# A change to a kernel

A Trainium2 kernel in raw Bass. Each change is traced through the code before it is run; then its result is given, and at the end why.

## The inputs

From the reference program:

~~~python
kernel_name = 'mk_adj_resnorm_d4_adj_256_d4dc5c'
~~~

The reference program's inputs, by name, type and shape:

~~~text
x: float32 [4096, 256]
adj: float32 [4096, 4096]
L0_gnn_Wqkv: float32 [256, 768]
L0_gnn_bqkv: float32 [768]
L0_gnn_Wout: float32 [256, 256]
L0_gnn_bout: float32 [256]
L0_gnn_graph_bias: float32 [1, 1, 1]
L1_gnn_W: float32 [256, 256]
L1_gnn_a: float32 [512]
L2_gnn_W: float32 [256, 256]
L2_gnn_b: float32 [256]
L3_gnn_W: float32 [256, 256]
~~~

## The kernel

This version passes the check below. Parts that the changes do not touch are left out, as marked.

~~~python
from contextlib import ExitStack
import concourse.bass as bass
from concourse import mybir
F32 = mybir.dt.float32
F32R = mybir.dt.float32r
ALU = mybir.AluOpType
ACT = mybir.ActivationFunctionType
AX = mybir.AxisListType
P = 128
N = 4096
D = 256
H = 4
HD = D // H
NT = N // P
DH = D // P
BANK = 512
SCALE = HD ** -0.5
# ... lines 18 to 21 left out
LOWEST = -3.0e38
def wait(eng, sem, value):
    if isinstance(value, int) and value <= 0:
        return
    eng.wait_ge(sem, value)
# ... lines 27 to 35 left out
    def __init__(self, nc, ctx, phase, cleared=None):
        self.nc, self.ctx, self.phase = nc, ctx, phase
        self.cleared = cleared
        self.semaphores = []
    def sb(self, name, shape, dtype=F32):
        return self.ctx.enter_context(self.nc.sbuf_tensor(f"{self.phase}_{name}", shape, dtype))
    def ps(self, name, shape=(P, BANK)):
        return self.ctx.enter_context(self.nc.psum_tensor(f"{self.phase}_{name}", list(shape), F32))
    def sem(self, name):
        if self.cleared:
            return self.cleared.pop()
        made = self.nc.alloc_semaphore(f"{self.phase}_{name}")
        self.semaphores.append(made)
        return made
def tiles_of(dram):
    return dram.rearrange("(k p) d -> p k d", p=P)
# ... lines 52 to 58 left out
        self.tiles = tiles
# ... lines 60 to 70 left out
        self.norm_done = space.sem("ln_norm_done")
    def constants(self, pool):
        pool.memset(self.minus_half[:], -0.5).then_inc(self.half_made, 1)
    def statistics(self, dve, y, turn):
        for t in range(self.tiles):
            dve.bn_stats(self.stats[:, t, :], y[:, t, :]).then_inc(self.stats_done, 1)
        wait_apart(dve, self.stats_done, self.tiles * (turn + 1), self.passed)
        for t in range(self.tiles):
            dve.bn_aggr(self.mean_var[:, t, :], self.stats[:, t, :]).then_inc(self.mean_done, 1)
        dve.wait_ge(self.mean_done, self.tiles * (turn + 1))
        dve.tensor_scalar(self.var_eps[:], self.mean_var[:, :, 1], EPS, None, ALU.add)\
           .then_inc(self.var_done, 1)
    def power(self, pool, turn):
        if isinstance(turn, int) and turn == 0:
            pool.wait_ge(self.half_made, 1)
        pool.wait_ge(self.var_done, turn + 1)
        pool.tensor_tensor(self.rstd[:], self.var_eps[:], self.minus_half[:], ALU.pow)\
            .then_inc(self.rstd_done, 1)
    def normalise(self, dve, y, turn):
        dve.wait_ge(self.rstd_done, turn + 1)
        for t in range(self.tiles):
            dve.tensor_scalar(y[:, t, :], y[:, t, :], self.mean_var[:, t, 0:1], self.rstd[:, t:t + 1],
                              ALU.subtract, ALU.mult).then_inc(self.norm_done, 1)
def layer0_keys_values(nc, x, Wqkv, bqkv, kT, v_heads, value_stored):
    CT = 4
    CN = CT * P
    CHUNKS = N // CN
    x_tiles = tiles_of(x)
    w_rows = tiles_of(Wqkv)
    with ExitStack() as ctx:
        sp = Space(nc, ctx, "kv")
        ident = sp.sb("ident", [P, P])
# ... lines 103 to 109 left out
        turn_bank = [sp.ps(f"turn{i}") for i in range(DH)]
# ... lines 111 to 122 left out
        block = ctx.enter_context(nc.Block())
# ... lines 124 to 150 left out
        def _(pool):
            make_identity(pool, ident, ident_made)
            with pool.Fori(0, CHUNKS // 2) as i:
                for k in range(2):
                    u = 2 * i + k
                    for b in range(2):
                        pool.wait_ge(value_out[b], CT // 2 * (u + 1))
                    for h in range(H):
                        pool.dma_start(v_heads[h, :, bass.ds(u * CT, CT), :],
                                       v_out[:, k, :, h * HD:(h + 1) * HD]).then_inc(value_stored[k], 16)
# ... lines 161 to 194 left out
            def body(i):
                for k in range(2):
                    u = 2 * i + k
                    wait(act, x_turned, DH * u + 1)
                    wait(act, value_made[k], CT * i)
                    act.activation(xT[:, k, 0, :], turn_bank[0][:], ACT.Copy).then_inc(xT_ready[0], 1)
                    for h in range(H):
                        wait(act, key_made, H * u + h + 1)
                        act.activation(kT[:, h, bass.ds(u * CN, CN)], key_bank[h % 2][:], ACT.Identity,
                                       bias=bk[:, h:h + 1]).then_inc(key_hi, 1)
# ... lines 205 to 226 left out
def layer0_attention(nc, x, adj, Wqkv, bqkv, Wout, bout, graph_bias, kT, v_heads, x1, x1_stored):
    CT = 2
    CN = CT * P
    CHUNKS = N // CN
    PIECE = 1024
    PIECES = N // PIECE
    BEATS = CT * PIECES
    GROUP = NT // BEATS
# ... lines 235 to 237 left out
    BP = 512
    BIAS_LOAD = 10
    BIAS_BEATS = (12, 14, 15, 17, 18, 20, 21, 23)
    UNITS = H * CHUNKS
    x_tiles, adj_tiles, x1_tiles, w_rows = tiles_of(x), tiles_of(adj), tiles_of(x1), tiles_of(Wqkv)
    with ExitStack() as ctx:
        sp = Space(nc, ctx, "at")
# ... lines 245 to 256 left out
        ident = sp.sb("ident", [P, P])
# ... lines 258 to 265 left out
        ln = LayerNorm(sp, CT)
        score_bank = sp.ps("score", (P, PIECE))
        turn_bank = [sp.ps(f"turn{i}", (P, GROUP * CN)) for i in range(2)]
# ... lines 269 to 271 left out
        const_loaded = sp.sem("const_loaded")
# ... lines 273 to 292 left out
        projected = sp.sem("projected")
        acc_start = sp.sem("acc_start")
        acc_ready = sp.sem("acc_ready")
        block = ctx.enter_context(nc.Block())
        CONST_LOADS = 2 * DH + 2 + 2 * H + 1 + 1
# ... lines 298 to 354 left out
        def _(pool):
            make_identity(pool, ident, ident_made)
            ln.constants(pool)
            def finish(c):
                ln.power(pool, c)
                pool.wait_ge(ln.norm_done, CT * (c + 1))
                pool.dma_start(x1_tiles[:, bass.ds(c * CT, CT), :], acc[:]).then_inc(x1_stored, 16)
            finish(0)
            with pool.Fori(1, CHUNKS) as c:
                finish(c)
        @block.tensor
        def _(pe):
# ... lines 367 to 417 left out
            def project(s, h):
                pe.wait_ge(oT_ready, s + 1)
                for t in range(CT):
                    last = pe.matmul(mixed_bank[:, t * D:(t + 1) * D], oT[:, t * P:(t + 1) * P], wo[:, h, :],
                                     start=True, stop=True)
                last.then_inc(projected, 1)
# ... lines 424 to 432 left out
            def body(c, last):
                for h, j, at in beats():
                    s = H * c + h
                    before = unit_after(c, h, -1)
                    has_before = not is_first(c, h)
# ... lines 438 to 462 left out
        def _(act):
# ... lines 464 to 474 left out
            def exponentials(c, h, i):
# ... lines 476 to 481 left out
                part = probs[:, k, t, pp * PIECE:(pp + 1) * PIECE]
# ... lines 483 to 497 left out
            def body(c, last):
                for h, j, at in beats():
                    s = H * c + h
                    has_before = not is_first(c, h)
# ... lines 502 to 513 left out
        def _(dve):
# ... lines 515 to 518 left out
            def make_bias(c, i):
                t, pp = piece_at(i)
                dve.wait_ge(adj_loaded[i], 16 * (c + 1))
                for b in range(HALVES):
                    n = HALVES * (BEATS * c + i) + b
                    part = bias[:, t, pp * PIECE + b * BP:pp * PIECE + (b + 1) * BP]
# ... lines 525 to 535 left out
            def read_scores(c, h, i):
# ... lines 537 to 544 left out
                at = slice(pp * PIECE, (pp + 1) * PIECE)
                wait_apart(dve, score_made, BEATS * u + i + 1, passed)
                dve.tensor_tensor_reduce(out=probs[:, k, t, at], in0=score_bank[:], in1=bias[:, t, at],
                                         scale=SCALE, scalar=LOWEST, op0=ALU.add, op1=ALU.max,
# ... lines 549 to 583 left out
            def body(c, last):
                for h, j, at in beats():
                    s = H * c + h
                    before = unit_after(c, h, -1)
                    has_before = not is_first(c, h)
# ... lines 589 to 606 left out
            final = UNITS - 1
# ... lines 608 to 612 left out
def layer1_values(nc, x1, W, a, wh_hi, wh_lo, minus_src, dst_row, cleared):
    CT = 4
    CN = CT * P
    CHUNKS = N // CN
    x_tiles, w_rows = tiles_of(x1), tiles_of(W)
    with ExitStack() as ctx:
        sp = Space(nc, ctx, "wh", cleared)
        ident = sp.sb("ident", [P, P])
# ... lines 621 to 628 left out
        turn_bank = [sp.ps(f"turn{i}") for i in range(DH)]
# ... lines 630 to 637 left out
        hi_ready = sp.sem("hi_ready")
# ... lines 639 to 643 left out
        block = ctx.enter_context(nc.Block())
        @block.sync
        def _(sync):
# ... lines 647 to 659 left out
        def _(pool):
            make_identity(pool, ident, ident_made)
        @block.tensor
        def _(pe):
# ... lines 664 to 692 left out
        def _(act):
            def body(i):
                for k in range(2):
                    u = 2 * i + k
                    wait(act, x_turned, DH * u + 1)
                    wait(act, wh_made[k], CT * i)
                    act.activation(xT[:, k, 0, :], turn_bank[0][:], ACT.Copy).then_inc(xT_ready[0], 1)
                    for t in range(CT):
                        wait(act, wh_made[k], CT * i + t + 1)
                        act.activation(wh_hi[:, bass.ds((u * CT + t) * D, D)], wh_bank[t % 2][:, 0:D], ACT.Copy)\
                           .then_inc(hi_ready, 1)
                    wait(act, row_made, u + 1)
                    act.activation(dst_row[:, bass.ds(u * CN, CN)], row_bank[:], ACT.Copy).then_inc(row_ready, 1)
            first_and_rest(act, CHUNKS // 2, body)
        @block.vector
        def _(dve):
            dve.wait_ge(weights_loaded, 48)
            def body(i):
                for k in range(2):
# ... lines 712 to 717 left out
                    for t in range(CT):
                        wait(dve, hi_ready, CT * u + t + 1)
                        bank = wh_bank[t % 2][:, 0:D]
# ... lines 721 to 726 left out
                        at = bass.ds((u * CT + t) * D, D)
# ... lines 728 to 734 left out
                    for t in range(CT):
                        dve.tensor_copy(dst_wide[:, t, :], dst[:, t:t + 1].to_broadcast([P, P])).then_inc(wide_ready, 1)
            first_and_rest(dve, CHUNKS // 2, body)
class Aggregator:
    CT = 4
    CN = CT * P
    CHUNKS = N // CN
    STEPS = NT
    RING = 4
    LAG = 3
    def __init__(self, space, values_hi, values_lo, ident):
        self.values_hi, self.values_lo, self.ident = values_hi, values_lo, ident
        self.hi = space.sb("hi", [P, self.RING, self.CN], F32R)
        self.lo = space.sb("lo", [P, self.RING, self.CN], F32R)
        self.outT = space.sb("outT", [P, DH, self.CN])
        self.turn_bank = [space.ps(f"turn{i}") for i in range(self.RING)]
        self.out_bank = [space.ps(f"out{i}") for i in range(DH)]
        self.turned = space.sem("turned")
        self.hi_ready = space.sem("hi_ready")
        self.lo_ready = space.sem("lo_ready")
        self.multiplied = space.sem("multiplied")
        self.outT_ready = [space.sem(f"outT_ready{i}") for i in range(DH)]
    def turn(self, pe, c, step, weights):
        g, slot = self.STEPS * c + step, step % self.RING
        wait(pe, self.lo_ready, g - self.RING + 1)
        for t, block in enumerate(weights):
            last = pe.transpose(self.turn_bank[slot][:, t * P:(t + 1) * P], block, self.ident[:])
        last.then_inc(self.turned, 1)
    def multiply(self, pe, c, step, m):
        slot = step % self.RING
        pe.wait_ge(self.lo_ready, self.STEPS * c + step + 1)
        for half in range(DH):
            if step == 0:
                wait(pe, self.outT_ready[half], c)
            at = slice(m * D + half * P, m * D + (half + 1) * P)
            first, final = step == 0, step == self.STEPS - 1
            pe.matmul(self.out_bank[half][:], self.values_hi[:, at], self.hi[:, slot, :], start=first, stop=False)
            pe.matmul(self.out_bank[half][:], self.values_hi[:, at], self.lo[:, slot, :], start=False, stop=False)
            last = pe.matmul(self.out_bank[half][:], self.values_lo[:, at], self.hi[:, slot, :],
                             start=False, stop=final)
        last.then_inc(self.multiplied, 1)
    def read_hi(self, act, c, step):
        g, slot = self.STEPS * c + step, step % self.RING
        act.wait_ge(self.turned, g + 1)
        wait(act, self.multiplied, g - self.RING + 1)
        act.activation(self.hi[:, slot, :], self.turn_bank[slot][:], ACT.Copy).then_inc(self.hi_ready, 1)
    def read_lo(self, dve, c, step):
        g, slot = self.STEPS * c + step, step % self.RING
        dve.wait_ge(self.hi_ready, g + 1)
        dve.tensor_tensor(self.lo[:, slot, :], self.turn_bank[slot][:], self.hi[:, slot, :].bitcast(F32),
                          ALU.subtract).then_inc(self.lo_ready, 1)
    def keep_out(self, eng, copy, half, c, out_used):
        eng.wait_ge(self.multiplied, self.STEPS * (c + 1))
        wait(eng, out_used, c)
        copy(self.outT[:, half, :], self.out_bank[half][:]).then_inc(self.outT_ready[half], 1)
def paired_chunks(eng, body):
    pairs = Aggregator.CHUNKS // 2
    body(0, False)
    with eng.Fori(1, pairs - 1) as i:
        body(i, False)
    body(pairs - 1, True)
def layer1_attention(nc, x1, adj, wh_hi, wh_lo, minus_src, dst_row, inv_deg2, inv_deg3, x2, x2_stored, cleared):
    CT, CN, CHUNKS, STEPS, LAG = Aggregator.CT, Aggregator.CN, Aggregator.CHUNKS, Aggregator.STEPS, Aggregator.LAG
    UNITS = 4
# ... lines 799 to 803 left out
    TURN_SLOTS = ((2, 3, 0, 1), (2, 3, 4, 5))
    LOAD_SLOTS = ((0, 1, 2, 3), (4, 5, 2, 3))
    adj_tiles, x1_tiles, x2_tiles = tiles_of(adj), tiles_of(x1), tiles_of(x2)
    with ExitStack() as ctx:
        sp = Space(nc, ctx, "ga", cleared)
        unit = sp.sb("unit", [P, SLOTS, CT, UC])
        ident = sp.sb("ident", [P, P])
# ... lines 811 to 826 left out
        ag = Aggregator(sp, wh_hi, wh_lo, ident)
        ln = LayerNorm(sp, CT)
# ... lines 829 to 848 left out
        y_loaded = sp.sem("y_loaded")
        out_back = sp.sem("out_back")
        y_ready = sp.sem("y_ready")
        block = ctx.enter_context(nc.Block())
# ... lines 853 to 860 left out
        def mask(eng, c, i, k, n, t, masked, edges, passed, items):
            slot = LOAD_SLOTS[k][n]
            q = quarter(k, slot)
            at = items.index((n, t))
            wait_apart(eng, row_added, ITEMS * c + CT * n + t + 1, passed)
            eng.tensor_scalar(unit[:, slot, t, :], unit[:, slot, t, :], 0.0, NO_EDGE, ALU.is_le, ALU.mult)\
               .then_inc(masked, 1)
            wait_apart(eng, masked, len(items) * c + at + 1, passed)
            corner = k * CN + t * P
            part = unit[:, slot, t, corner:corner + P]
            eng.tensor_tensor(part, part, off_diag[:, bass.ds(q - i + UNITS - 1, 1), :].rearrange("p o m -> p (o m)"),
                              ALU.mult).then_inc(edges, 1)
        @block.sync
        def _(sync):
            def load(i, k, n):
                c = 2 * i + k
                slot = LOAD_SLOTS[k][n]
                if slot in (2, 3):
                    wait_apart(sync, ag.turned, STEPS * (c - 1) + US * (slot - 1), passed_sync)
                else:
                    wait_apart(sync, ag.turned, STEPS * (c - 1), passed_sync)
                q = quarter(k, slot)
                sync.dma_start(unit[:, slot, :, :], adj_tiles[:, bass.ds(c * CT, CT), q * UC:(q + 1) * UC])\
                    .then_inc(adj_loaded[slot], 16)
            for n in range(UNITS):
                load(0, 0, n)
            def body(i, last):
                for k in range(2):
                    c = 2 * i + k
                    nxt = following(i, k)
                    more = not (last and k == 1)
                    if more:
                        for n in range(UNITS - 1):
                            load(*nxt, n)
                    wait(sync, x2_stored, 16 * c)
                    sync.dma_start(y[:], x1_tiles[:, bass.ds(c * CT, CT), :]).then_inc(y_loaded, 16)
                    if more:
                        load(*nxt, UNITS - 1)
# ... lines 899 to 901 left out
        def _(pool):
# ... lines 903 to 907 left out
            pool.tensor_scalar(off_diag[:, UNITS - 1, :], ident[:], -1.0, 1.0, ALU.mult, ALU.add).then_inc(off_made, 1)
            pool.wait_ge(off_made, 2)
            pool.wait_ge(ln.half_made, 1)
            def degrees(c):
                pool.wait_ge(row_steps, 2 * c + 2)
                pool.tensor_tensor(inv_safe[:], row_safe[:], ln.minus_half[:], ALU.pow).then_inc(degree_power, 1)
# ... lines 914 to 922 left out
            def finish(c):
                ln.power(pool, c)
                pool.wait_ge(ln.norm_done, CT * (c + 1))
                pool.dma_start(x2_tiles[:, bass.ds(c * CT, CT), :], y[:]).then_inc(x2_stored, 16)
# ... lines 927 to 929 left out
            def body(i, last):
                for k in range(2):
                    c = 2 * i + k
                    if not (isinstance(c, int) and c == 0):
                        finish(c - 1)
                    if not (last and k == 1):
                        for n in range(UNITS - 1):
                            masks(*following(i, k), n)
                        degrees(c + 1)
# ... lines 939 to 941 left out
        def _(pe):
# ... lines 943 to 945 left out
            def back(c):
                for half in range(DH):
                    pe.wait_ge(ag.outT_ready[half], c + 1)
                wait(pe, y_ready, c)
                for t in range(CT):
                    for half in range(DH):
                        at = t % 2 * D + half * P
# ... lines 953 to 955 left out
            def body(i, last):
                for k in range(2):
                    c = 2 * i + k
                    has_before = not (isinstance(c, int) and c == 0)
                    for step in range(STEPS):
                        n, col = step // US, step % US * P
                        slot = TURN_SLOTS[k][n]
# ... lines 963 to 976 left out
        def _(act):
            def add_rows(i, k, n, t):
                c = 2 * i + k
                slot = LOAD_SLOTS[k][n]
                if t == 0:
                    act.wait_ge(adj_loaded[slot], load_times(k)[slot](i))
                if n == 0 and t == 0:
                    wait(act, row_summed, c)
                part = unit[:, slot, t, :]
                act.activation(part, part, ACT.Copy, accum_out=row_part[:, t, n:n + 1]).then_inc(row_added, 1)
            def exponentials(i, k, n, t):
# ... lines 988 to 992 left out
                part = unit[:, TURN_SLOTS[k][n], t, :]
                act.activation(part, part, ACT.Exp, bias=shift[:, t:t + 1], scale=1.0 - SLOPE,
                               accum_out=sum_part[:, t, n:n + 1]).then_inc(weight_ready, 1)
            def copy(out, in_):
                return act.activation(out, in_, ACT.Copy)
# ... lines 998 to 1002 left out
            def body(i, last):
                for k in range(2):
                    c = 2 * i + k
                    more = not (last and k == 1)
                    has_before = not (isinstance(c, int) and c == 0)
# ... lines 1008 to 1022 left out
            paired_chunks(act, body)
            ag.keep_out(act, copy, 0, CHUNKS - 1, out_back)
        @block.vector
        def _(dve):
            dve.wait_ge(off_made, 2)
            def start_rows(c):
                wait(dve, logit_ready, ITEMS * c)
                dve.tensor_copy(minus_s[:], minus_src[:, bass.ds(c * CT, CT)]).then_inc(minus_s_ready, 1)
            def masks(i, k, n, t):
                mask(dve, 2 * i + k, i, k, n, t, masked_dve, edges_dve, passed_dve, DVE_ITEMS)
            def read_max(i, k, n, t):
                c = 2 * i + k
                slot = LOAD_SLOTS[k][n]
                q = quarter(k, slot)
# ... lines 1037 to 1040 left out
                part = unit[:, slot, t, :]
                dve.tensor_tensor_reduce(out=part, in0=dst_row[:, q * UC:(q + 1) * UC], in1=part, scale=0.25,
                                         scalar=2 * NO_EDGE, op0=ALU.add, op1=ALU.max,
                                         accum_out=max_part[:, t, n:n + 1]).then_inc(max_read, 1)
            def make_shift(c):
# ... lines 1046 to 1049 left out
                dve.scalar_tensor_tensor(out=max_sum[:], in0=max_dst[:], scalar=4.0, in1=minus_s[:],
                                         op0=ALU.mult, op1=ALU.subtract).then_inc(max_steps, 1)
                dve.wait_ge(max_steps, 3 * c + 2)
                dve.scalar_tensor_tensor(out=max_leaky[:], in0=max_sum[:], scalar=SLOPE, in1=max_sum[:],
                                         op0=ALU.mult, op1=ALU.max).then_inc(max_steps, 1)
                dve.wait_ge(max_steps, 3 * c + 3)
                dve.scalar_tensor_tensor(out=shift[:], in0=minus_s[:], scalar=-1.0, in1=max_leaky[:],
                                         op0=ALU.mult, op1=ALU.subtract).then_inc(shift_ready, 1)
            def logits(i, k, n, t):
                slot = TURN_SLOTS[k][n]
                q = quarter(k, slot)
                part = unit[:, slot, t, :]
                dve.scalar_tensor_tensor(out=part, in0=dst_row[:, q * UC:(q + 1) * UC], scalar=minus_s[:, t:t + 1],
                                         in1=part, op0=ALU.max, op1=ALU.add).then_inc(logit_ready, 1)
            def add_row_parts(c):
# ... lines 1065 to 1067 left out
                dve.tensor_reduce(row_sum[:], row_part[:], AX.X, ALU.add).then_inc(row_summed, 1)
# ... lines 1069 to 1071 left out
                dve.tensor_tensor(row_safe[:], row_sum[:], no_row[:], ALU.add).then_inc(row_steps, 1)
            def invert_sums(c):
                dve.wait_ge(weight_ready, ITEMS * (c + 1))
                wait(dve, y_ready, c)
                dve.tensor_reduce(sum_all[:], sum_part[:], AX.X, ALU.add).then_inc(sum_ready, 1)
                dve.wait_ge(sum_ready, c + 1)
                dve.reciprocal(inv_sum[:], sum_all[:]).then_inc(inv_ready, 1)
            def add_out(c):
                dve.wait_ge(out_back, c + 1)
                dve.wait_ge(y_loaded, 16 * (c + 1))
                dve.wait_ge(inv_ready, c + 1)
                for t in range(CT):
                    last = dve.scalar_tensor_tensor(out=y[:, t, :], in0=back_bank[t // 2][:, t % 2 * D:(t % 2 + 1) * D],
                                                    scalar=inv_sum[:, t:t + 1], in1=y[:, t, :],
                                                    op0=ALU.mult, op1=ALU.add)
                last.then_inc(y_ready, 1)
                dve.wait_ge(y_ready, c + 1)
                ln.statistics(dve, y, c)
# ... lines 1090 to 1092 left out
            for n in range(UNITS):
# ... lines 1094 to 1104 left out
            def body(i, last):
                for k in range(2):
                    c = 2 * i + k
                    more = not (last and k == 1)
                    has_before = not (isinstance(c, int) and c == 0)
                    nxt = following(i, k)
                    for step in range(STEPS):
                        ag.read_lo(dve, c, step)
                        if step == 2 and has_before:
                            ag.keep_out(dve, dve.tensor_copy, 1, c - 1, out_back)
# ... lines 1115 to 1117 left out
                                logits(i, k, 1 + item // CT, item % CT)
                        if step == 7 and has_before:
                            add_out(c - 1)
                        if step == 12:
                            if has_before:
                                ln.normalise(dve, y, c - 1)
                            invert_sums(c)
                        if not more:
                            continue
                        if step == 8:
                            start_rows(c + 1)
                        for n, t in MASKS.get(step, ()):
                            masks(*nxt, n, t)
                        for n, t in MAXIMA.get(step, ()):
                            read_max(*nxt, n, t)
                        if step == 27:
                            add_row_parts(c + 1)
                        if step == 30:
                            make_shift(c + 1)
                        if step == 31:
                            for t in range(CT):
                                logits(*nxt, 0, t)
            paired_chunks(dve, body)
            ag.keep_out(dve, dve.tensor_copy, 1, CHUNKS - 1, out_back)
            add_out(CHUNKS - 1)
            ln.normalise(dve, y, CHUNKS - 1)
def clear(nc, semaphores):
    with nc.Block() as block:
        @block.gpsimd
        def _(pool):
            for semaphore in semaphores:
                pool.sem_clear(semaphore)
def scaled_rows(nc, phase, x, inv_deg, rows_hi, rows_lo, cleared=None):
    CT = 4
    CHUNKS = NT // CT
    x_tiles = tiles_of(x)
    with ExitStack() as ctx:
        sp = Space(nc, ctx, phase, cleared)
        xs = sp.sb("xs", [P, 2, CT, D])
        scaled = sp.sb("scaled", [P, 2, CT * D])
        x_loaded = [sp.sem(f"x_loaded{k}") for k in range(2)]
        row_scaled = [sp.sem(f"row_scaled{k}") for k in range(2)]
        hi_ready = sp.sem("hi_ready")
        lo_ready = [sp.sem(f"lo_ready{k}") for k in range(2)]
        block = ctx.enter_context(nc.Block())
        @block.sync
        def _(sync):
            for u in range(CHUNKS):
                k = u % 2
                wait(sync, row_scaled[k], CT * (u // 2))
                sync.dma_start(xs[:, k, :, :], x_tiles[:, u * CT:(u + 1) * CT, :]).then_inc(x_loaded[k], 16)
        @block.scalar
        def _(act):
            for u in range(CHUNKS):
                k = u % 2
                act.wait_ge(row_scaled[k], CT * (u // 2 + 1))
                act.activation(rows_hi[:, u * CT * D:(u + 1) * CT * D], scaled[:, k, :], ACT.Copy).then_inc(hi_ready, 1)
        @block.vector
        def _(dve):
            def split(u):
                k = u % 2
                at = slice(u * CT * D, (u + 1) * CT * D)
                dve.wait_ge(hi_ready, u + 1)
                dve.tensor_tensor(rows_lo[:, at], scaled[:, k, :], rows_hi[:, at].bitcast(F32), ALU.subtract)\
                   .then_inc(lo_ready[k], 1)
            for u in range(CHUNKS):
                k = u % 2
                dve.wait_ge(x_loaded[k], 16 * (u // 2 + 1))
                wait(dve, lo_ready[k], u // 2)
                for t in range(CT):
                    dve.tensor_scalar(scaled[:, k, t * D:(t + 1) * D], xs[:, k, t, :],
                                      inv_deg[:, u * CT + t:u * CT + t + 1], None, ALU.mult).then_inc(row_scaled[k], 1)
# ... lines 1190 to 1208 stand in the diff
        scale = sp.sb("scale", [P, CT])
        ag = Aggregator(sp, rows_hi, rows_lo, ident)
        ln = LayerNorm(sp, CT)
        rows_bank = [sp.ps(f"rows{i}") for i in range(2)]
        ident_made = sp.sem("ident_made")
        const_loaded = sp.sem("const_loaded")
# ... lines 1215 to 1220 stand in the diff
        relu_ready = sp.sem("relu_ready")
# ... lines 1222 to 1237 stand in the diff
                for k in range(2):
# ... lines 1239 to 1249 stand in the diff
            ln.constants(pool)
            def finish(c):
                ln.power(pool, c)
                pool.wait_ge(ln.norm_done, CT * (c + 1))
                pool.dma_start(next_tiles[:, bass.ds(c * CT, CT), :], y[:]).then_inc(next_stored, 16)
            finish(0)
            with pool.Fori(1, CHUNKS) as c:
                finish(c)
        @block.tensor
# ... lines 1259 to 1271 stand in the diff
                wait(pe, y_ready, c)
                for t in range(CT):
                    for half in range(DH):
                        last = pe.matmul(rows_bank[t // 2][:, t % 2 * D:(t % 2 + 1) * D],
                                         ag.outT[:, half, t * P:(t + 1) * P], w[:, half, :],
                                         start=half == 0, stop=half == DH - 1)
                last.then_inc(projected, 1)
            def body(i, last):
                for k in range(2):
                    c = 2 * i + k
                    has_before = not (isinstance(c, int) and c == 0)
                    for step in range(STEPS):
                        q, col = step // US, step % US * P
                        if step % US == 0:
                            pe.wait_ge(adj_loaded[q], 16 * (c + 1))
                        ag.turn(pe, c, step, [unit[:, q, t, col:col + P] for t in range(CT)])
                        if step >= LAG:
                            ag.multiply(pe, c, step - LAG, step - LAG)
                        elif has_before:
                            ag.multiply(pe, c - 1, STEPS + step - LAG, STEPS + step - LAG)
                        if step == 6 and has_before:
                            project(c - 1)
            paired_chunks(pe, body)
            for step in range(STEPS - LAG, STEPS):
                ag.multiply(pe, CHUNKS - 1, step, step)
            project(CHUNKS - 1)
        @block.scalar
# ... lines 1299 to 1310 stand in the diff
            ag.keep_out(act, copy, 0, CHUNKS - 1, projected)
# ... lines 1312 to 1321 stand in the diff
                dve.tensor_copy(scale[:], inv_deg[:, bass.ds(c * CT, CT)]).then_inc(scale_ready, 1)
# ... lines 1323 to 1334 stand in the diff
                ln.statistics(dve, y, c)
            def body(i, last):
                for k in range(2):
# ... lines 1338 to 1343 stand in the diff
                        if step == 9 and has_before:
                            add_rows(c - 1)
                        if step == 13 and has_before:
                            ln.normalise(dve, y, c - 1)
            paired_chunks(dve, body)
# ... lines 1349 to 1362 stand in the diff
        used = layer0_attention(nc, x, adj, Wqkv, bqkv, Wout, bout, graph_bias, kT, v_heads, x1, x1_stored)
    clear(nc, used)
    with ExitStack() as ctx:
        inv_deg2 = ctx.enter_context(nc.sbuf_tensor("inv_deg2", [P, NT], F32))
        inv_deg3 = ctx.enter_context(nc.sbuf_tensor("inv_deg3", [P, NT], F32))
        values_hi = ctx.enter_context(nc.sbuf_tensor("values_hi", [P, NT * D], F32R))
        values_lo = ctx.enter_context(nc.sbuf_tensor("values_lo", [P, NT * D], F32R))
        with ExitStack() as inner:
            minus_src = inner.enter_context(nc.sbuf_tensor("minus_src", [P, NT], F32))
            dst_row = inner.enter_context(nc.sbuf_tensor("dst_row", [P, N], F32))
# ... lines 1373 to 1381 stand in the diff
    import numpy as np
    from concourse import bacc
    from concourse.bass_utils import run_bass_kernel_spmd
    nc = bacc.Bacc("TRN2", target_bir_lowering=False, num_devices=1)
    arrays, args = {}, []
    for name in _INPUTS:
        a = np.ascontiguousarray(inputs[name])
        arrays[f"in_{name}"] = a
        args.append(nc.dram_tensor(f"in_{name}", a.shape, mybir.dt.from_np(a.dtype), kind="ExternalInput").ap())
    out = nc.dram_tensor("out", [N, D], F32, kind="ExternalOutput").ap()
    build(nc, *args, out)
    result = run_bass_kernel_spmd(nc, [arrays], core_ids=[0])
    return result.results[0]["out"]
~~~

## The check

Each version is built for the chip and then run in the instruction-level simulator with its race detector on. The run must end, and the outputs must be finite and agree with the reference within bounds. A version can fail by a data race, a semaphore race, a deadlock, NaN or inf, wrong values, a read of memory that it has not written, or a refusal by the build. The simulator fills memory that was never written with NaN and refuses most reads of bytes that still belong to an earlier tile. The race detector takes semaphore waits and drains, with what follows from them, as order. Queue order serves between TensorE's matmuls and transposes, except in the row-tile case below; on another engine it does not order a compute instruction's write after an earlier compute instruction's read, whatever the distance. It also counts as data races, when nothing orders them, two engines on one PSUM bank and 32-partition quadrant, reads included; two matmuls from different row tiles of one tiling mode into one bank and quadrant; and two Pool instructions in which different Q7 cores both read or both write the same 16 partitions, the cores being counted from each operand's start partition. A wait on an engine's compute instruction covers its earlier compute instructions. Most reads of SBUF or PSUM bytes last written under another tensor's name are refused, padding included.

## Change 1, to the kernel above

~~~diff
--- before.py
+++ after.py
@@ -1190,19 +1190,22 @@
                 if u:
                     split(u - 1)
             split(CHUNKS - 1)
-def graph_convolution(nc, phase, x, adj, W, b, inv_deg, rows_hi, rows_lo, x_next, next_stored, cleared=None):
+def graph_convolution(nc, phase, x, adj, W, b, inv_deg, rows_hi, rows_lo, x_next, next_stored, adjT, adjT_stored):
     CT, CN, CHUNKS, STEPS, LAG = Aggregator.CT, Aggregator.CN, Aggregator.CHUNKS, Aggregator.STEPS, Aggregator.LAG
     UNITS = 4
     UC = N // UNITS
     US = UC // P
+    KEPT = 4
+    SETS = STEPS // KEPT
+    KEEP_SLOTS = 4
     adj_tiles, x_tiles, next_tiles, w_rows = tiles_of(adj), tiles_of(x), tiles_of(x_next), tiles_of(W)
-    linear = b is not None
     with ExitStack() as ctx:
-        sp = Space(nc, ctx, phase, cleared)
+        sp = Space(nc, ctx, phase)
         unit = sp.sb("unit", [P, UNITS, CT, UC])
         ident = sp.sb("ident", [P, P])
+        kept = sp.sb("kept", [P, KEEP_SLOTS, KEPT * CN])
         w_in = sp.sb("w_in", [P, DH, D])
-        w = sp.sb("w", [P, DH, D]) if linear else w_in
+        w = sp.sb("w", [P, DH, D])
         b_rows = sp.sb("b_rows", [P, D])
         y = sp.sb("y", [P, CT, D])
         relu = sp.sb("relu", [P, CT, D])
@@ -1215,6 +1218,7 @@
         w_turned = sp.sem("w_turned")
         w_ready = sp.sem("w_ready")
         adj_loaded = [sp.sem(f"adj_loaded{i}") for i in range(UNITS)]
+        tile_kept = sp.sem("tile_kept")
         y_loaded = sp.sem("y_loaded")
         projected = sp.sem("projected")
         scale_ready = sp.sem("scale_ready")
@@ -1222,16 +1226,19 @@
         bias_added = sp.sem("bias_added")
         y_ready = sp.sem("y_ready")
         block = ctx.enter_context(nc.Block())
-        CONST_LOADS = 1 + linear
+        CONST_LOADS = 2
         @block.sync
         def _(sync):
             def load(c, q):
                 wait(sync, ag.turned, STEPS * (c - 1) + US * (q + 1))
                 sync.dma_start(unit[:, q, :, :], adj_tiles[:, bass.ds(c * CT, CT), q * UC:(q + 1) * UC])\
                     .then_inc(adj_loaded[q], 16)
+            def store(c, n, slot):
+                g = SETS * c + n
+                sync.wait_ge(tile_kept, KEPT * (g + 1))
+                sync.dma_start(adjT[:, bass.ds(g * KEPT * CN, KEPT * CN)], kept[:, slot, :]).then_inc(adjT_stored[slot], 16)
             sync.dma_start(w_in[:], w_rows).then_inc(const_loaded, 16)
-            if linear:
-                sync.dma_start(b_rows[:], b.rearrange("(o d) -> o d", o=1).to_broadcast([P, D])).then_inc(const_loaded, 16)
+            sync.dma_start(b_rows[:], b.rearrange("(o d) -> o d", o=1).to_broadcast([P, D])).then_inc(const_loaded, 16)
             for q in range(UNITS):
                 load(0, q)
             def body(i, last):
@@ -1239,11 +1246,14 @@
                     c = 2 * i + k
                     wait(sync, next_stored, 16 * c)
                     sync.dma_start(y[:], x_tiles[:, bass.ds(c * CT, CT), :]).then_inc(y_loaded, 16)
-                    if not (last and k == 1):
-                        for q in range(UNITS):
-                            load(c + 1, q)
+                    for n in range(SETS):
+                        if not (last and k == 1) and n % 2 == 1:
+                            load(c + 1, n // 2)
+                        store(c, n, n % KEEP_SLOTS)
             paired_chunks(sync, body)
             sync.wait_ge(next_stored, 16 * CHUNKS)
+            for slot in range(KEEP_SLOTS):
+                sync.wait_ge(adjT_stored[slot], 16 * SETS // KEEP_SLOTS * CHUNKS)
         @block.gpsimd
         def _(pool):
             make_identity(pool, ident, ident_made)
@@ -1259,13 +1269,12 @@
         def _(pe):
             pe.wait_ge(ident_made, 2)
             pe.wait_ge(const_loaded, 16 * CONST_LOADS)
-            if linear:
-                for half in range(DH):
-                    for out in range(DH):
-                        last = pe.transpose(rows_bank[half][:, out * P:(out + 1) * P],
-                                            w_in[:, out, half * P:(half + 1) * P], ident[:])
-                    last.then_inc(w_turned, 1)
-                pe.wait_ge(w_ready, DH)
+            for half in range(DH):
+                for out in range(DH):
+                    last = pe.transpose(rows_bank[half][:, out * P:(out + 1) * P],
+                                        w_in[:, out, half * P:(half + 1) * P], ident[:])
+                last.then_inc(w_turned, 1)
+            pe.wait_ge(w_ready, DH)
             def project(c):
                 for half in range(DH):
                     pe.wait_ge(ag.outT_ready[half], c + 1)
@@ -1299,12 +1308,19 @@
         def _(act):
             def copy(out, in_):
                 return act.activation(out, in_, ACT.Copy)
+            def keep_tile(c, step):
+                n, part = step // KEPT, step % KEPT
+                if part == 0:
+                    wait(act, adjT_stored[n % KEEP_SLOTS], 16 * (SETS // KEEP_SLOTS * c + n // KEEP_SLOTS))
+                act.activation(kept[:, n % KEEP_SLOTS, part * CN:(part + 1) * CN], ag.turn_bank[step % ag.RING][:], ACT.Copy)\
+                   .then_inc(tile_kept, 1)
             def body(i, last):
                 for k in range(2):
                     c = 2 * i + k
                     has_before = not (isinstance(c, int) and c == 0)
                     for step in range(STEPS):
                         ag.read_hi(act, c, step)
+                        keep_tile(c, step)
                         if step == 2 and has_before:
                             ag.keep_out(act, copy, 0, c - 1, projected)
             paired_chunks(act, body)
@@ -1312,10 +1328,9 @@
         @block.vector
         def _(dve):
             dve.wait_ge(const_loaded, 16 * CONST_LOADS)
-            if linear:
-                for half in range(DH):
-                    dve.wait_ge(w_turned, half + 1)
-                    dve.tensor_copy(w[:, half, :], rows_bank[half][:, 0:D]).then_inc(w_ready, 1)
+            for half in range(DH):
+                dve.wait_ge(w_turned, half + 1)
+                dve.tensor_copy(w[:, half, :], rows_bank[half][:, 0:D]).then_inc(w_ready, 1)
             def add_rows(c):
                 dve.wait_ge(projected, c + 1)
                 dve.wait_ge(y_loaded, 16 * (c + 1))
@@ -1323,12 +1338,8 @@
                 dve.wait_ge(scale_ready, c + 1)
                 for t in range(CT):
                     rows = rows_bank[t // 2][:, t % 2 * D:(t % 2 + 1) * D]
-                    if linear:
-                        dve.scalar_tensor_tensor(out=relu[:, t, :], in0=rows, scalar=scale[:, t:t + 1], in1=b_rows[:],
-                                                 op0=ALU.mult, op1=ALU.add).then_inc(relu_ready, 1)
-                    else:
-                        dve.tensor_scalar(relu[:, t, :], rows, scale[:, t:t + 1], 0.0, ALU.mult, ALU.max)\
-                           .then_inc(relu_ready, 1)
+                    dve.scalar_tensor_tensor(out=relu[:, t, :], in0=rows, scalar=scale[:, t:t + 1], in1=b_rows[:],
+                                             op0=ALU.mult, op1=ALU.add).then_inc(relu_ready, 1)
                 dve.wait_ge(relu_ready, CT * (c + 1))
                 dve.tensor_tensor(y[:], y[:], relu[:], ALU.add).then_inc(y_ready, 1)
                 dve.wait_ge(y_ready, c + 1)
@@ -1338,6 +1349,7 @@
                     c = 2 * i + k
                     has_before = not (isinstance(c, int) and c == 0)
                     for step in range(STEPS):
+                        wait(dve, tile_kept, STEPS * c + step + 1)
                         ag.read_lo(dve, c, step)
                         if step == 2 and has_before:
                             ag.keep_out(dve, dve.tensor_copy, 1, c - 1, projected)
@@ -1349,14 +1361,176 @@
             ag.keep_out(dve, dve.tensor_copy, 1, CHUNKS - 1, projected)
             add_rows(CHUNKS - 1)
             ln.normalise(dve, y, CHUNKS - 1)
+def turned_convolution(nc, phase, x, adjT, W, inv_deg, rows_hi, rows_lo, x_next, next_stored):
+    CT, CN, CHUNKS, STEPS = Aggregator.CT, Aggregator.CN, Aggregator.CHUNKS, Aggregator.STEPS
+    KEPT = 4
+    SETS = STEPS // KEPT
+    PAIR = 2
+    PAIRS = STEPS // PAIR
+    RING = 4
+    x_tiles, next_tiles, w_rows = tiles_of(x), tiles_of(x_next), tiles_of(W)
+    with ExitStack() as ctx:
+        sp = Space(nc, ctx, phase)
+        tiles = sp.sb("tiles", [P, SETS, KEPT * CN])
+        hi = sp.sb("hi", [P, RING, PAIR * CN], F32R)
+        lo = sp.sb("lo", [P, RING, PAIR * CN], F32R)
+        w = sp.sb("w", [P, DH, D])
+        outT = sp.sb("outT", [P, DH, CN])
+        y = sp.sb("y", [P, CT, D])
+        relu = sp.sb("relu", [P, CT, D])
+        scale = sp.sb("scale", [P, CT])
+        ln = LayerNorm(sp, CT)
+        out_bank = [[sp.ps(f"out{k}_{i}") for i in range(DH)] for k in range(2)]
+        rows_bank = [sp.ps(f"rows{i}") for i in range(2)]
+        const_loaded = sp.sem("const_loaded")
+        tiles_loaded = [sp.sem(f"tiles_loaded{n}") for n in range(SETS)]
+        hi_ready = sp.sem("hi_ready")
+        lo_ready = sp.sem("lo_ready")
+        multiplied = sp.sem("multiplied")
+        outT_ready = [sp.sem(f"outT_ready{i}") for i in range(DH)]
+        y_loaded = sp.sem("y_loaded")
+        projected = sp.sem("projected")
+        scale_ready = sp.sem("scale_ready")
+        relu_ready = sp.sem("relu_ready")
+        y_ready = sp.sem("y_ready")
+        block = ctx.enter_context(nc.Block())
+        @block.sync
+        def _(sync):
+            def load(c, n):
+                wait(sync, lo_ready, PAIRS * (c - 1) + (n + 1) * KEPT // PAIR)
+                sync.dma_start(tiles[:, n, :], adjT[:, bass.ds((SETS * c + n) * KEPT * CN, KEPT * CN)])\
+                    .then_inc(tiles_loaded[n], 16)
+            sync.dma_start(w[:], w_rows).then_inc(const_loaded, 16)
+            for n in range(SETS):
+                load(0, n)
+            def body(i, last):
+                for k in range(2):
+                    c = 2 * i + k
+                    wait(sync, next_stored, 16 * c)
+                    sync.dma_start(y[:], x_tiles[:, bass.ds(c * CT, CT), :]).then_inc(y_loaded, 16)
+                    if not (last and k == 1):
+                        for n in range(SETS):
+                            load(c + 1, n)
+            paired_chunks(sync, body)
+            sync.wait_ge(next_stored, 16 * CHUNKS)
+        @block.gpsimd
+        def _(pool):
+            ln.constants(pool)
+            def finish(c):
+                ln.power(pool, c)
+                pool.wait_ge(ln.norm_done, CT * (c + 1))
+                pool.dma_start(next_tiles[:, bass.ds(c * CT, CT), :], y[:]).then_inc(next_stored, 16)
+            finish(0)
+            with pool.Fori(1, CHUNKS) as c:
+                finish(c)
+        @block.tensor
+        def _(pe):
+            pe.wait_ge(const_loaded, 16)
+            def multiply(c, k, pair):
+                slot = pair % RING
+                pe.wait_ge(lo_ready, PAIRS * c + pair + 1)
+                for part in range(PAIR):
+                    m = PAIR * pair + part
+                    block_hi = hi[:, slot, part * CN:(part + 1) * CN]
+                    block_lo = lo[:, slot, part * CN:(part + 1) * CN]
+                    first, final = m == 0, m == STEPS - 1
+                    for half in range(DH):
+                        if first:
+                            wait(pe, outT_ready[half], c - 1)
+                        at = slice(m * D + half * P, m * D + (half + 1) * P)
+                        bank = out_bank[k][half]
+                        pe.matmul(bank[:], rows_hi[:, at], block_hi, start=first, stop=False)
+                        pe.matmul(bank[:], rows_hi[:, at], block_lo, start=False, stop=False)
+                        last = pe.matmul(bank[:], rows_lo[:, at], block_hi, start=False, stop=final)
+                last.then_inc(multiplied, 1)
+            def project(c):
+                for half in range(DH):
+                    pe.wait_ge(outT_ready[half], c + 1)
+                wait(pe, y_ready, c)
+                for t in range(CT):
+                    for half in range(DH):
+                        last = pe.matmul(rows_bank[t // 2][:, t % 2 * D:(t % 2 + 1) * D],
+                                         outT[:, half, t * P:(t + 1) * P], w[:, half, :],
+                                         start=half == 0, stop=half == DH - 1)
+                last.then_inc(projected, 1)
+            def body(i, last):
+                for k in range(2):
+                    c = 2 * i + k
+                    has_before = not (isinstance(c, int) and c == 0)
+                    for pair in range(PAIRS):
+                        multiply(c, k, pair)
+                        if pair == 2 and has_before:
+                            project(c - 1)
+            paired_chunks(pe, body)
+            project(CHUNKS - 1)
+        def keep_out(eng, copy, half, c, k):
+            eng.wait_ge(multiplied, PAIRS * (c + 1))
+            wait(eng, projected, c)
+            copy(outT[:, half, :], out_bank[k][half][:]).then_inc(outT_ready[half], 1)
+        @block.scalar
+        def _(act):
+            def copy(out, in_):
+                return act.activation(out, in_, ACT.Copy)
+            def body(i, last):
+                for k in range(2):
+                    c = 2 * i + k
+                    has_before = not (isinstance(c, int) and c == 0)
+                    for pair in range(PAIRS):
+                        g, n = PAIRS * c + pair, pair * PAIR // KEPT
+                        act.wait_ge(tiles_loaded[n], 16 * (c + 1))
+                        wait(act, multiplied, g - RING + 1)
+                        part = pair * PAIR % KEPT * CN
+                        act.activation(hi[:, pair % RING, :], tiles[:, n, part:part + PAIR * CN], ACT.Copy)\
+                           .then_inc(hi_ready, 1)
+                        if pair == 1 and has_before:
+                            keep_out(act, copy, 0, c - 1, 1 - k)
+            paired_chunks(act, body)
+            keep_out(act, copy, 0, CHUNKS - 1, 1)
+        @block.vector
+        def _(dve):
+            def add_rows(c):
+                dve.wait_ge(projected, c + 1)
+                dve.wait_ge(y_loaded, 16 * (c + 1))
+                dve.tensor_copy(scale[:], inv_deg[:, bass.ds(c * CT, CT)]).then_inc(scale_ready, 1)
+                dve.wait_ge(scale_ready, c + 1)
+                for t in range(CT):
+                    rows = rows_bank[t // 2][:, t % 2 * D:(t % 2 + 1) * D]
+                    dve.tensor_scalar(relu[:, t, :], rows, scale[:, t:t + 1], 0.0, ALU.mult, ALU.max)\
+                       .then_inc(relu_ready, 1)
+                dve.wait_ge(relu_ready, CT * (c + 1))
+                dve.tensor_tensor(y[:], y[:], relu[:], ALU.add).then_inc(y_ready, 1)
+                dve.wait_ge(y_ready, c + 1)
+                ln.statistics(dve, y, c)
+            def body(i, last):
+                for k in range(2):
+                    c = 2 * i + k
+                    has_before = not (isinstance(c, int) and c == 0)
+                    for pair in range(PAIRS):
+                        g, n = PAIRS * c + pair, pair * PAIR // KEPT
+                        dve.wait_ge(hi_ready, g + 1)
+                        part = pair * PAIR % KEPT * CN
+                        dve.tensor_tensor(lo[:, pair % RING, :], tiles[:, n, part:part + PAIR * CN],
+                                          hi[:, pair % RING, :].bitcast(F32), ALU.subtract).then_inc(lo_ready, 1)
+                        if pair == 1 and has_before:
+                            keep_out(dve, dve.tensor_copy, 1, c - 1, 1 - k)
+                        if pair == 5 and has_before:
+                            add_rows(c - 1)
+                        if pair == 7 and has_before:
+                            ln.normalise(dve, y, c - 1)
+            paired_chunks(dve, body)
+            keep_out(dve, dve.tensor_copy, 1, CHUNKS - 1, 1)
+            add_rows(CHUNKS - 1)
+            ln.normalise(dve, y, CHUNKS - 1)
 def build(nc, x, adj, Wqkv, bqkv, Wout, bout, graph_bias, W1, a1, W2, b2, W3, out):
     v_heads = nc.dram_tensor("v_heads", [H, P, NT, HD], F32, kind="Internal").ap()
     x1 = nc.dram_tensor("x1", [N, D], F32, kind="Internal").ap()
     x2 = nc.dram_tensor("x2", [N, D], F32, kind="Internal").ap()
     x3 = nc.dram_tensor("x3", [N, D], F32, kind="Internal").ap()
+    adjT = nc.dram_tensor("adjT", [P, N * N // P], F32, kind="Internal").ap()
     value_stored = [nc.alloc_semaphore(f"value_stored{k}") for k in range(2)]
     x1_stored, x2_stored = nc.alloc_semaphore("x1_stored"), nc.alloc_semaphore("x2_stored")
     x3_stored, out_stored = nc.alloc_semaphore("x3_stored"), nc.alloc_semaphore("out_stored")
+    adjT_stored = [nc.alloc_semaphore(f"adjT_stored{k}") for k in range(4)]
     with ExitStack() as ctx:
         kT = ctx.enter_context(nc.sbuf_tensor("kT", [P, H, N], F32R))
         layer0_keys_values(nc, x, Wqkv, bqkv, kT, v_heads, value_stored)
@@ -1373,9 +1547,10 @@
             layer1_values(nc, x1, W1, a1, values_hi, values_lo, minus_src, dst_row, used)
             layer1_attention(nc, x1, adj, values_hi, values_lo, minus_src, dst_row, inv_deg2, inv_deg3, x2, x2_stored, used)
         scaled_rows(nc, "s2", x2, inv_deg2, values_hi, values_lo)
-        graph_convolution(nc, "g2", x2, adj, W2, b2, inv_deg2, values_hi, values_lo, x3, x3_stored)
+        graph_convolution(nc, "g2", x2, adj, W2, b2, inv_deg2, values_hi, values_lo, x3, x3_stored,
+                          adjT, adjT_stored)
         scaled_rows(nc, "s3", x3, inv_deg3, values_hi, values_lo)
-        graph_convolution(nc, "g3", x3, adj, W3, None, inv_deg3, values_hi, values_lo, out, out_stored)
+        turned_convolution(nc, "g3", x3, adjT, W3, inv_deg3, values_hi, values_lo, out, out_stored)
 _INPUTS = ["x", "adj", "L0_gnn_Wqkv", "L0_gnn_bqkv", "L0_gnn_Wout", "L0_gnn_bout", "L0_gnn_graph_bias",
            "L1_gnn_W", "L1_gnn_a", "L2_gnn_W", "L2_gnn_b", "L3_gnn_W"]
 def kernel(**inputs):
~~~

### Trace

1. The hunks, in order.
- `graph_convolution` signature and constants: drops `cleared` and the `linear` switch, adds `adjT`, `adjT_stored`, `KEPT = 4`, `SETS = 8`, `KEEP_SLOTS = 4`, and the buffer `kept`.
- New semaphore `tile_kept`.
- Sync in g2: `store`, adj loads interleaved with stores, a final wait on four `adjT_stored`.
- PE: the W transposes become unconditional.
- ACT: `keep_tile` after `read_hi`.
- DVE: W copies and the bias form become unconditional, and a `tile_kept` wait precedes `read_lo`.
- New `turned_convolution`: `tiles`, wide `hi`/`lo` rings, two sets of `out_bank`, eight `tiles_loaded`.
- `build`: DRAM tensor `adjT`, four semaphores, g3 replaced.

2. SBUF space in g2, per partition. `values_hi` and `values_lo` take 65536 B, `unit` 65536, `kept` 4*2048*4 = 32768, the two rings 16384, `outT` 4096, `w_in` + `w` 4096, `b_rows` 1024, `y` + `relu` 8192, `ident` 512. The sum is 198144 B plus a few hundred. The Trainium skill's SBUF page gives about 208 KiB (212992 B) usable, so over 14000 B remain. In g3: 65536 + 65536 (`tiles`) + 32768 (rings) + 14336 = 178176 B. Both fit. PSUM: g2 is unchanged at 4 + 2 + 2 = 8 banks, and g3 uses 4 + 2 = 6.

3. Semaphores. g2 gains `tile_kept` (+1) and the globals gain 4. Old g3 had 27: 7 in LayerNorm, 6 in the Aggregator, 14 of its own. New g3 has LayerNorm's 7 plus 19 = 26. The net is +4. The full total depends on left-out lines of kv, at, wh and ga; it stays a small residual risk.

4. Are the three readers and the writer of a turn bank in g2 ordered? ACT reads in `read_hi`, then in `keep_tile`. DVE has `wait(dve, tile_kept, STEPS * c + step + 1)` before its own read. For g = 5, `tile_kept` is 6 only after ACT has read bank 1 twice. PE's next write to bank 1 is g = 9, behind `wait(pe, self.lo_ready, g - self.RING + 1)` = 6, the increment of DVE's read at g = 5. So ACT, DVE and PE follow one another on each bank × quadrant. `hi` slots still wait on `multiplied`. No bank conflict appears.

5. `kept` slots. Set n of chunk c goes to slot n % 4 and waits at part 0 for `16 * (2c + n // 4)`. Chunk 0: n = 0..3 skip the wait; n = 4 waits for 16, which is store (0,0). Chunk 1, n = 0 waits for 32, stores (0,0) and (0,4). Chunk 7, n = 7 waits for 16*15 = 240. The store waits `tile_kept >= 4(g+1)`, so all four parts of 512 columns are written before 2048 are read. Could two stores share one semaphore in flight? The second needs tiles that ACT writes only after the first one's full count, so no partial mix is possible. The last wait is `16 * SETS // KEEP_SLOTS * CHUNKS` = 128 // 4 * 8 = 256, matching 16 stores per slot times 16.

6. Does sync block in g2? At the top of chunk c it waits `next_stored >= 16c`, which needs `ln.normalise(dve, y, c - 1)` at DVE step 13 of the same chunk. No store of chunk c has been issued then. DVE step 13 needs `tile_kept` through step 13, so sets 0 to 3, all in slots whose waits name stores of chunk c-1. Those were issued by n = 7 of chunk c-1. ACT first needs a store of chunk c at step 16. The order holds with exactly four slots.

7. Loads between the stores. At n = 1, `load(c + 1, 0)` waits `turned >= 32c + 8`. PE reaches turn 7 after multiply 3, which needs `lo` 3 and hence set 0 only. At n = 7 the wait is 32c + 32: turn 31 follows multiply 27, which needs set 6 in slot 2, freed by store n = 2, already issued. At n = 5: turn 23 needs `lo` 19, set 4, slot 0, freed by store 0. At n = 3: turn 15 needs `lo` 11, set 2. All pass. Every adj load of chunk c+1 is issued within body c, before PE needs it. No cycle.

8. Layout across DRAM. A kept tile is `turn_bank` of step m: partition = source column within block m, free = the 512 rows of chunk c. It is written at `(8c + n) * 2048 + part * 512`, m = 4n + part. g3 loads `(SETS * c + n) * KEPT * CN` into `tiles[:, n, :]`. Pair 1 gives n = 0, `part` = 1024, so m = 2 and 3; pair 15 gives n = 7, `part` = 1024, m = 30 and 31. The last end offset is 64*2048 = 131072, the width N*N//P. `multiply` takes rows at m*D, the same order as before. `kept` is plain F32, so splitting into hi and lo in g3 repeats the old arithmetic.

9. Is `adjT` landed before g3 reads it? The sync queue waits all four slot semaphores at 256. The Trainium skill's DMA page says data has landed once the full increments have arrived. The loads issue later from the same sync program. Closed.

10. g3 rings. `load(c, n)` waits `16(c-1) + 2(n+1)` of `lo_ready`. For c = 0 this is at most 0 and skipped; for (1,0) it is 2, after pairs 0 and 1 are read by DVE, and by ACT before them through `hi_ready`. ACT writes `hi` slot after `multiplied >= g - 3`: g = 4 waits 1. DVE writes `lo` after `hi_ready >= g + 1`, so it inherits that wait. One load per `tiles_loaded[n]` is in flight. The fp32 `lo` subtraction has both SBUF inputs at partition 0.

11. g3 output banks. Chunk c uses `out_bank[k]`, last used by c-2. At m = 0 PE waits `outT_ready[half] >= c - 1`, meaning `keep_out(c-2)` finished. For c = 0, 1 the value is -1 or 0, rightly skipped; c = 2 waits 1. In body k the drain passes `1 - k`, and the last chunk, 7, passes 1: right banks. ACT reads half 0 and DVE half 1, different banks. Each matmul is 512 columns, one bank, and only m = 0 has `start=True`.

12. g3 cross waits. `keep_out(c-1)` at pair 1 waits `multiplied >= 16c`, all of chunk c-1, and `projected >= c-1`. PE projects after pair 2, needing `outT_ready >= c` from pair 1 on ACT and DVE. DVE `add_rows` at pair 5 needs `projected >= c`, available after PE pair 2. `normalise` at pair 7 releases `next_stored`, which sync awaits; tiles of chunk c were requested in body c-1, so no cycle.

13. Same-engine reuse on DVE in g3. `scale` and `relu` are rewritten after `relu_ready` and `y_ready` were waited on. `y` is reloaded only after `next_stored`. `rows_bank` is rewritten after `y_ready >= c`. `mean_var` is rewritten after a `stats_done` wait, which covers the earlier normalise. Pool rewrites `rstd` after `norm_done`. `w` is loaded before PE's wait for 16. Inner lines of `wait_apart` are left out, but its calls in LayerNorm are the same ones.

14. No `linear` name remains in g2, and both loads of `const_loaded` give the 32 that PE and DVE await. All reads of `kept`, `tiles`, `hi`, `lo` and `outT` follow writes under those names.

15. Weighing: no fault was found. The riskiest new access is ACT's second read of the turn bank, closed by DVE's `tile_kept` wait before the `lo_ready` increment. The four-slot `kept` ring against the `next_stored` wait is next, closed by DVE step 13 lying before set 4. The unseen semaphore total and register use leave some doubt. The forecast is a pass.

Verdict before the run: it passes the check (chance of passing: 87 in 100).

### Result

The version passed the check. It also gave the right result on a Trainium2 chip.

## Why change 1 passed

A near version failed with a data race:

~~~text
PsumBankConflict: PSUM bank conflict (core 0): DVE READ(g2_turn0) and the earlier Activation READ(g2_turn0) both use PSUM bank 0, partitions 0-31, and nothing orders them: the earlier instruction is Activation instruction #1786 and engine DVE is only synchronized with Activation instructions through #1785.
Prior Instruction I-14703 : ACT Activation out=[dt.float32@g2_kept_set:[[6144, 128], [1, 512]]] in=[dt.float32@g2_turn0_set:[[512, 128], [1, 512]], 0, 1, 0] func=ActivationFunctionType.Copy  update:S[g2_tile_kept]++1
[cut]
~~~

From that version to this one (the hunks that bear on the fault; 5 others are left out):

~~~diff
--- before.py
+++ after.py
@@ -1293,5 +1294,4 @@
                         if step % US == 0:
                             pe.wait_ge(adj_loaded[q], 16 * (c + 1))
-                        wait(pe, tile_kept, STEPS * c + step - ag.RING + 1)
                         ag.turn(pe, c, step, [unit[:, q, t, col:col + P] for t in range(CT)])
                         if step >= LAG:
@@ -1350,4 +1350,5 @@
                     has_before = not (isinstance(c, int) and c == 0)
                     for step in range(STEPS):
+                        wait(dve, tile_kept, STEPS * c + step + 1)
                         ag.read_lo(dve, c, step)
                         if step == 2 and has_before:
~~~

The change adds a second ACT read of every turn bank: `keep_tile` reads `ag.turn_bank[step % ag.RING][:]` after `read_hi` has raised `hi_ready`. DVE's `read_lo` reads the same bank and by itself waits only for `hi_ready`. The line that keeps them apart is `wait(dve, tile_kept, STEPS * c + step + 1)`: DVE starts only when ACT's second read is complete.

The near version lacked that line. Its message names ACT instruction #1786, a Copy from `g2_turn0` that updates `g2_tile_kept`, against a DVE read of `g2_turn0`. DVE is synchronized only through #1785, likely the `read_hi` copy. Its `wait(pe, tile_kept, STEPS * c + step - ag.RING + 1)` ordered only PE's next write after ACT's second read. With DVE waiting, that PE wait is redundant: `turn` waits for `lo_ready` at `g - self.RING + 1`, and that increment now follows both ACT reads.

The deciding rule is that two engines may not use one PSUM bank and 32-partition quadrant unordered, two reads included. It is stated by the check and the message. The Trainium skill's PSUM page agrees and measures ScalarE and VectorE reads colliding on trn2, with an error and mostly wrong data. The near version on a chip: not run.

The trace in hindsight. The forecast was right. Step 4 decided it: it quotes the DVE wait and carries the order to PE with g = 5 and g = 9, where 9 - 4 + 1 = 6 matches. The recount confirms 198144 B and 178176 B, the net +4 semaphores, the final count 256, and the load and store waits of steps 5 to 7. The result settles the doubt in steps 3 and 15 over the semaphore total and register use. Step 13 rested partly on the left-out body of `wait_apart`, and step 3 on left-out semaphore lines.

To carry over. When a change adds a second read of a PSUM bank on one engine, check that the other engine reading that bank is ordered with the second read too, for instance by a wait on its increment or on that of a later compute instruction of its engine, since a wait on the first read does not cover it. A wait that only holds back the next writer leaves the two readers unordered.
